# A change to a kernel

A Trainium2 kernel in Tile. Each change is traced through the code before it is run; then its result is given, and at the end why.

## The inputs

From the reference program:

~~~python
kernel_name = 'mk_conv_attn_hybrid_d2_conv_nchw256_99c4c0'
~~~

The reference program's inputs, by name, type and shape:

~~~text
x: float32 [2, 256, 48, 48]
L0_conv_Wq: float32 [256, 256]
L0_conv_bq: float32 [256]
L0_conv_Wk: float32 [256, 256]
L0_conv_bk: float32 [256]
L0_conv_Wv: float32 [256, 256]
L0_conv_bv: float32 [256]
L0_conv_Wp: float32 [64, 2]
L0_conv_bp: float32 [64]
L0_conv_Wfc: float32 [2304, 256]
L0_conv_w1: float32 [256, 1, 3, 3]
L0_conv_w2: float32 [256, 1, 3, 3]
L0_conv_rate1: float32 []
L0_conv_rate2: float32 []
L1_attn_W_in: float32 [1160, 256]
L1_attn_conv_w: float32 [640, 4]
L1_attn_conv_b: float32 [640]
L1_attn_dt_bias: float32 [8]
L1_attn_A_log: float32 [8]
L1_attn_Dp: float32 [8]
L1_attn_gnorm_w: float32 [512]
L1_attn_norm_w: float32 [256]
L1_attn_W_out: float32 [256, 512]
L1_ffn_Wg: float32 [256, 8]
L1_ffn_bg: float32 [8]
L1_ffn_W1: float32 [8, 256, 1024]
L1_ffn_b1: float32 [8, 1024]
L1_ffn_W2: float32 [8, 1024, 256]
L1_ffn_b2: float32 [8, 256]
~~~

## The kernel

This version passes the check below. Parts that the changes do not touch are left out, as marked.

~~~python
from contextlib import ExitStack
import numpy as np
import concourse.bass as bass
import concourse.tile as tile
from concourse import mybir
from concourse._compat import with_exitstack
F32 = mybir.dt.float32
AF = mybir.ActivationFunctionType
ALU = mybir.AluOpType
AX = mybir.AxisListType
P = 128
B, C, H, W = 2, 256, 48, 48
N = H * W
NH = C // P
HD = 64
PAD = 3
HP = H + 2 * PAD
QR, QC = 8, 16
KR, KC = QR + 2 * PAD, QC + 2 * PAD
NKEY = KR * KC
KCH = ((0, 5), (5, 5), (10, 4))
NRB, NCB = H // QR, W // QC
NATT = 3
NEG = -3.0e38
DI, DS, SH = 512, 64, 8
CONV = DI + 2 * DS
NM = CONV // P
DPROJ = 2 * DI + 2 * DS + SH
NJ = 3
TB = NJ * P
NBLK = N // TB
E, HID = 8, 1024
NHC = HID // P
F32_EPS = float(np.finfo(np.float32).eps)
_VEC = {}
_n = 0
for _name, _k in (
    ("bq", NH), ("bk", NH), ("bp", 1), ("w1", NH * 9), ("w2", NH * 9), ("norm_w", NH),
    ("gnorm_w", DI // P), ("conv_w", NM * 4), ("conv_b", NM), ("b1", E * NHC),
):
    _VEC[_name] = (_n, _n + _k)
    _n += _k
NVEC = _n
_ROW = {}
_n = 0
for _name, _k in (
    ("bv", C), ("dt_bias", SH), ("A_log", SH), ("Dp", SH), ("bg", E), ("rate1", 1), ("rate2", 1),
):
    _ROW[_name] = (_n, _n + _k)
    _n += _k
NROW = _n
_CST = {}
_n = 0
for _name, _k in (
    ("ident", P), ("le", P), ("gt", P), ("group", P), ("amask", NKEY), ("rank", E),
):
    _CST[_name] = (_n, _n + _k)
    _n += _k
NCST = _n
def bcast(ap, axis, shape):
    return ap.unsqueeze(axis).to_broadcast(shape)
def together(*streams):
    streams = list(streams)
    while streams:
        for s in list(streams):
            if next(s, StopIteration) is StopIteration:
                streams.remove(s)
        yield
def interleave(*streams):
    for _ in together(*streams):
        pass
class Kernel:
    def __init__(self, ctx, tc, ins, out):
        self.ctx, self.tc, self.nc = ctx, tc, tc.nc
        self.ins, self.out = ins, out
    def pool(self, name, bufs, ctx=None, **kw):
        return (ctx or self.ctx).enter_context(self.tc.tile_pool(name=name, bufs=bufs, **kw))
    def bank(self):
        return self.ps.tile([P, 512], F32, tag="bank", name="bank")
    def banks(self):
        return self.ps2.tile([P, 2, 512], F32, tag="banks", name="banks")
    def setup(self):
        nc, ins = self.nc, self.ins
        self.ps = self.pool("ps", 4, space=bass.MemoryType.PSUM)
        self.ps2 = self.pool("ps2", 2, space=bass.MemoryType.PSUM)
        self.const = const = self.pool("const", 1)
        self.small = self.pool("small", 4)
        cst = const.tile([P, NCST], F32, name="cst")
        nc.sync.dma_start(cst, ins["cst"])
        vec = const.tile([P, NVEC], F32, name="vec")
        nc.sync.dma_start(vec, ins["vec"])
        row = const.tile([P, NROW], F32, name="row")
        nc.sync.dma_start(row, ins["row"].to_broadcast([P, NROW]))
        self.c = {k: cst[:, a:b] for k, (a, b) in _CST.items()}
        self.v = {k: vec[:, a:b] for k, (a, b) in _VEC.items()}
        self.r = {k: row[:, a:b] for k, (a, b) in _ROW.items()}
        self.ident = self.c["ident"]
        self.half = const.tile([P, 8], F32, name="half")
        nc.vector.memset(self.half, -0.5)
        self.ones = const.tile([P, DS], F32, name="ones")
        nc.vector.memset(self.ones, 1.0)
    def rsqrt(self, out, in_, eps, scale=1.0):
        nc = self.nc
        k = in_.shape[-1]
        t = self.small.tile([P, k], F32, tag=f"rs{k}", name="rs")
        nc.vector.tensor_scalar(t, in_, scale, eps, ALU.mult, ALU.add)
        nc.gpsimd.tensor_tensor(out, t, self.half[:, :k], ALU.pow)
    def layer0(self, ctx):
        nc, ins, v, r = self.nc, self.ins, self.v, self.r
        wts = self.pool("l0w", 1, ctx)
        self.xpp = self.pool("xpp", 1, ctx)
        self.att = self.pool("att", NATT, ctx)
        w = {}
        for k in ("Wq", "Wk", "Wv"):
            w[k] = wts.tile([P, NH, C], F32, name=k)
            nc.scalar.dma_start(w[k], ins[k].rearrange("(h p) o -> p h o", p=P))
        wp = wts.tile([2, P], F32, name="wp")
        nc.scalar.dma_start(wp, ins["Wp"])
        pos = self.xpp.tile([2, HP, HP], F32, tag="kp0", name="pos")
        nc.scalar.dma_start(pos, ins["pos"].rearrange("a (r c) -> a r c", r=HP))
        bq8 = wts.tile([P, NH], F32, name="bq8")
        nc.vector.tensor_scalar(bq8, v["bq"], HD ** -0.5, None, ALU.mult)
        bkp = wts.tile([P, NH], F32, name="bkp")
        nc.vector.tensor_scalar(bkp, v["bk"], v["bp"], None, ALU.add)
        w2r = wts.tile([P, NH * 9], F32, name="w2r")
        nc.vector.tensor_scalar(w2r, v["w2"], r["rate2"], None, ALU.mult)
        pe = wts.tile([P, HP, HP], F32, name="pe")
        for g in range(6):
            ps = self.bank()
            nc.tensor.matmul(ps[:, : 9 * HP], lhsT=wp, rhs=pos[:, 9 * g : 9 * g + 9, :], start=True, stop=True)
            nc.scalar.copy(pe[:, 9 * g : 9 * g + 9, :], ps[:, : 9 * HP].rearrange("p (r c) -> p r c", r=9))
        self.l0 = dict(w, bq8=bq8, bkp=bkp, w2r=w2r, pe=pe)
        for b in range(B):
            self.layer0_image(b)
            if b == 0:
                self.scale_weights()
    def group_norm(self, b, h):
        nc = self.nc
        x = self.x[b][:, h, :]
        st = self.small.tile([P, 6, 6], F32, tag="gst", name="gst")
        for i in range(6):
            nc.vector.bn_stats(st[:, i, :], x[:, i * 384 : (i + 1) * 384])
        mv = self.small.tile([P, 2], F32, tag="gmv", name="gmv")
        nc.vector.bn_aggr(mv, st)
        ps = self.bank()
        nc.tensor.matmul(ps[:, 0:1], lhsT=self.c["group"], rhs=mv[:, 0:1], start=True, stop=True)
        mean = self.small.tile([P, 1], F32, tag="gmean", name="gmean")
        nc.vector.tensor_copy(mean, ps[:, 0:1])
        d = self.small.tile([P, 1], F32, tag="gd", name="gd")
        nc.vector.tensor_sub(d, mv[:, 0:1], mean)
        vd = self.small.tile([P, 1], F32, tag="gvd", name="gvd")
        nc.vector.scalar_tensor_tensor(vd, d, d, mv[:, 1:2], ALU.mult, ALU.add)
        ps = self.bank()
        nc.tensor.matmul(ps[:, 0:1], lhsT=self.c["group"], rhs=vd, start=True, stop=True)
        rstd = self.small.tile([P, 1], F32, tag="grstd", name="grstd")
        self.rsqrt(rstd, ps[:, 0:1], 1e-5)
        xp = self.xpp.tile([P, HP, HP], F32, tag=f"xp{h}", name=f"xp{h}")
# ... lines 158 to 170 left out
    def conv_steps(self, b, xp):
        nc = self.nc
        def taps(o, i, w, off, first):
            for k in sorted(range(9), key=lambda k: k != 4):
                di, dj = k // 3 - 1, k % 3 - 1
                r0, r1 = max(0, -di), min(H, H - di)
                c0, c1 = max(0, -dj), min(W, W - dj)
                src = i[:, off + r0 + di : off + r1 + di, off + c0 + dj : off + c1 + dj]
                dst = o[:, r0:r1, c0:c1]
                if first and k == 4:
                    nc.vector.tensor_scalar(dst, src, w[:, k : k + 1], None, ALU.mult)
                else:
                    nc.vector.scalar_tensor_tensor(dst, src, w[:, k : k + 1], dst, ALU.mult, ALU.add)
                if k not in (0, 4):
                    yield
        for h in range(NH):
            cols = slice(9 * h, 9 * h + 9)
            hid = self.att.tile([P, H, W], F32, tag="hid", name="hid", bufs=1)
            yield from taps(hid, xp[h], self.v["w1"][:, cols], PAD, True)
# ... lines 190 to 192 left out
    def layer0_image(self, b):
        nc, l0 = self.nc, self.l0
        xp = [self.group_norm(b, h) for h in range(NH)]
        q, kp = [], []
        for h in range(NH):
            qh = self.xpp.tile([P, NRB, NCB, QR * QC], F32, tag=f"q{h}", name=f"q{h}")
# ... lines 199 to 213 left out
            kh = self.xpp.tile([P, HP, HP], F32, tag=f"kp{h}", name=f"kp{h}")
# ... lines 215 to 227 left out
        def blocks(first):
            for i in range(first, NRB * NCB, NATT):
                yield from self.attend(b, i // NCB, i % NCB, xp, q, kp)
        interleave(*[blocks(i) for i in range(NATT)], self.conv_steps(b, xp))
    def attend(self, b, rb, cb, xp, q, kp):
        nc, l0, att = self.nc, self.l0, self.att
        r0, c0 = rb * QR, cb * QC
        win = att.tile([P, NH, NKEY], F32, tag="win", name="win")
# ... lines 236 to 239 left out
        val = att.tile([P, len(KCH), C], F32, tag="val", name="val")
# ... lines 241 to 249 left out
        prob = att.tile([P, 4, NKEY], F32, tag="prob", name="prob")
        top = self.small.tile([P, 4], F32, tag="top", name="top")
# ... lines 252 to 265 left out
        ntop = self.small.tile([P, 4], F32, tag="ntop", name="ntop")
        nc.vector.tensor_scalar(ntop, top, -1.0, None, ALU.mult)
        den = self.small.tile([P, 4], F32, tag="den", name="den")
# ... lines 269 to 272 left out
        rden = self.small.tile([P, 4], F32, tag="rden", name="rden")
# ... lines 274 to 278 left out
        for h in range(NH):
            pt = att.tile([P, 2, len(KCH), P], F32, tag="pt", name="pt")
# ... lines 281 to 287 left out
            nc.scalar.copy(
                pt[:full, :, :2, :].rearrange("p j i q -> p j (i q)"), ps[:full, :, : 2 * P],
            )
            nc.scalar.copy(pt[:last, :, 2, :], ps[:last, :, 2 * P : 3 * P])
            yield
            po = self.bank()
            for j in range(2):
                a = 2 * h + j
                for i, (kr, nr) in enumerate(KCH):
                    nk = nr * KC
                    nc.tensor.matmul(
                        po[j * HD : (j + 1) * HD, :P], lhsT=val[:nk, i, a * HD : (a + 1) * HD], rhs=pt[:nk, j, i, :],
                        start=i == 0, stop=i == len(KCH) - 1,
                    )
            x = self.x[b][:, h, :].rearrange("p (r c) -> p r c", r=H)[:, r0 : r0 + QR, c0 : c0 + QC]
            nc.vector.tensor_tensor(x, po[:, :P].rearrange("p (r c) -> p r c", r=QR), x, ALU.add)
    def mamba(self, ctx):
        self.m = self.pool("m", 2, ctx)
        self.state, self.halo = {}, {}
        interleave(*[self.mamba_image(b) for b in range(B)])
    def mamba_weights(self):
        nc, ins, r = self.nc, self.ins, self.r
        wts = self.pool("l1w", 1)
        win = wts.tile([P, NH, DPROJ], F32, name="win")
        nc.sync.dma_start(win, ins["W_in"].rearrange("(h p) o -> p h o", p=P))
        wout = wts.tile([P, DI // P, C], F32, name="wout")
        nc.sync.dma_start(wout, ins["W_out"].rearrange("(h p) o -> p h o", p=P))
        wg = wts.tile([P, NH, E], F32, name="wg")
        nc.sync.dma_start(wg, ins["Wg"].rearrange("(h p) o -> p h o", p=P))
        b2 = wts.tile([E, C], F32, name="b2")
        nc.sync.dma_start(b2, ins["b2"])
        na = wts.tile([P, SH], F32, name="na")
        nc.scalar.activation(na, r["A_log"], AF.Exp)
        nc.vector.tensor_scalar(na, na, -1.0, None, ALU.mult)
        self.l1 = dict(win=win, wout=wout, wg=wg, b2=b2, na=na)
    def scale_weights(self):
        nc, l1, v = self.nc, self.l1, self.v
        for name, norm, n in (("win", "norm_w", NH), ("wout", "gnorm_w", DI // P)):
            for k in range(n):
                w = l1[name][:, k, :]
                nc.gpsimd.tensor_scalar(w, w, v[norm][:, k : k + 1], None, ALU.mult)
    def transposes(self, out, pieces, engine=None):
        nc = self.nc
        ps = self.bank()
        n = 0
        for piece in pieces:
            k = piece.shape[0]
            nc.tensor.transpose(ps[: piece.shape[-1], n : n + k], piece, self.ident[:k, :k])
            n += k
        (engine or nc.scalar.copy)(out, ps[:, :n])
    def halves(self, ap):
        return ap.rearrange("p (k q) -> p k q", k=NH)
    def residual(self, g, j):
        b, blk = divmod(g, NBLK)
        return self.x[b][:, :, blk * TB + j * P : blk * TB + (j + 1) * P]
    def layer_norm(self, t, eps):
        nc, small, nj = self.nc, self.small, len(t)
        st = small.tile([P, nj, 6], F32, tag=f"lst{nj}", name="lst")
        mv = small.tile([P, nj, 2], F32, tag=f"lmv{nj}", name="lmv")
        for j in range(nj):
            nc.vector.bn_stats(st[:, j, :], t[j])
            nc.vector.bn_aggr(mv[:, j, :], st[:, j, :])
        rstd = small.tile([P, nj], F32, tag=f"lrs{nj}", name="lrs")
        self.rsqrt(rstd, mv[:, :, 1], eps)
        return mv, rstd
    def project(self, ps, lhs, rhs):
        for k in range(NH):
            self.nc.tensor.matmul(ps, lhsT=lhs(k), rhs=rhs(k), start=k == 0, stop=k == NH - 1)
    def mamba_image(self, b):
        tail = iter(())
        for blk in range(NBLK):
            block = {}
            yield from together(self.mamba_front(b, blk, block), tail)
            tail = iter(())
            for j in range(NJ):
                yield from together(self.scan_chunk(b, blk, j, block), tail)
                tail = self.mamba_tail(b * NBLK + blk, j, block)
        yield from tail
    def mamba_front(self, b, blk, block):
        nc, l1, small = self.nc, self.l1, self.small
        t0 = blk * TB
        win = l1["win"]
        t = self.m.tile([P, NJ, C], F32, tag="al", name="t")
# ... lines 371 to 374 left out
        ms = small.tile([P, NJ], F32, tag="ms", name="ms")
        nc.vector.tensor_mul(ms, rs, rs)
        nc.vector.tensor_mul(ms, ms, mv[:, :, 1])
        rr = small.tile([P, NJ], F32, tag="rr", name="rr")
        self.rsqrt(rr, ms, F32_EPS)
        u = self.m.tile([P, NJ, C], F32, tag="mt", name="u")
# ... lines 381 to 391 left out
        xn = self.m.tile([P, NH, TB], F32, tag="xn", name="xn")
# ... lines 393 to 395 left out
        raw = self.m.tile([P, NM, TB + 3], F32, tag="raw", name="raw")
# ... lines 397 to 404 left out
        self.halo[b] = small.tile([P, NM, 3], F32, tag=f"halo{b}", name="halo", bufs=2)
        nc.vector.tensor_copy(self.halo[b], raw[:, :, TB : TB + 3])
        yield
        xc = self.m.tile([P, NM, TB], F32, tag="xc", name="xc")
# ... lines 409 to 419 left out
        ct = self.m.tile([DS, TB], F32, tag="ct", name="ct")
        nc.sync.dma_start(ct, xc[DS:P, NM - 1, :])
        z = self.m.tile([P, NJ, DI], F32, tag="z", name="z")
# ... lines 423 to 429 left out
        dt = small.tile([P, NJ, SH], F32, tag="dt", name="dt")
        nc.vector.tensor_tensor(
            dt, pd[:, : NJ * SH].rearrange("p (j s) -> p j s", j=NJ), bcast(self.r["dt_bias"], 1, [P, NJ, SH]), ALU.add
        )
        self.softplus(dt)
        a = small.tile([P, NJ, SH], F32, tag="a", name="a")
        nc.vector.tensor_tensor(a, dt, bcast(l1["na"], 1, [P, NJ, SH]), ALU.mult)
        lg = small.tile([P, NJ, E], F32, tag="lg", name="lg")
        block.update(xc=xc, bt=bt, ct=ct, z=z, dt=dt, a=a, lg=lg)
    def mamba_tail(self, g, j, block):
        nc, l1, small, lg, y = self.nc, self.l1, self.small, block["lg"], block["y", j]
        sq = self.m.tile([P, DI], F32, tag="yi", name="sq")
        ss = small.tile([P, 1], F32, tag="ss", name="ss")
        nc.scalar.activation(sq, y, AF.Square, accum_out=ss)
        rg = small.tile([P, 1], F32, tag="rg", name="rg")
        self.rsqrt(rg, ss, 1e-5, 1.0 / DI)
        yield
        yt = self.m.tile([P, DI // P, P], F32, tag="yt", name="yt")
        self.transposes(
            yt.rearrange("p k q -> p (k q)"), [y[:, k * P : (k + 1) * P] for k in range(DI // P)]
        )
        yield
        ps = self.bank()
        for k in range(DI // P):
            nc.tensor.matmul(
                ps[:, :C], lhsT=yt[:, k, :], rhs=l1["wout"][:, k, :], start=k == 0, stop=k == DI // P - 1
            )
        hj = self.residual(g, j)
        nc.vector.scalar_tensor_tensor(hj, self.halves(ps[:, :C]), rg, hj, ALU.mult, ALU.add)
        mv2, rs2 = self.layer_norm([hj], 1e-5)
        u2 = self.m.tile([P, C], F32, tag="yt", name="u2")
        nc.vector.tensor_scalar(self.halves(u2), hj, mv2[:, 0, 0:1], rs2, ALU.subtract, ALU.mult)
        yield
        u2t = self.u2t[g][:, :, j * P : (j + 1) * P]
        ps = self.bank()
        for k in range(NH):
            nc.tensor.transpose(ps[:, k * P : (k + 1) * P], u2[:, k * P : (k + 1) * P], self.ident)
        nc.scalar.copy(u2t, ps[:, :C].rearrange("p (k q) -> p k q", k=NH))
        yield
        ps = self.bank()
        self.project(ps[:, :E], lambda k: u2t[:, k, :], lambda k: l1["wg"][:, k, :])
        nc.vector.tensor_tensor(lg[:, j, :], ps[:, :E], self.r["bg"], ALU.add)
        if j == NJ - 1:
            self.gate(g, lg)
    def softplus(self, x):
        nc, small = self.nc, self.small
        e, w, c = (small.tile([P, NJ, SH], F32, tag=f"sp{k}", name=f"sp{k}") for k in range(3))
        nc.vector.tensor_scalar(e, x, -1.0, None, ALU.mult)
        nc.vector.tensor_tensor(e, e, x, ALU.min)
        nc.scalar.activation(e, e, AF.Exp)
        nc.vector.tensor_scalar(w, e, 1.0, None, ALU.add)
        nc.vector.tensor_scalar(c, w, -1.0, None, ALU.add)
        nc.vector.tensor_sub(c, e, c)
        nc.vector.reciprocal(e, w)
        nc.vector.tensor_mul(c, c, e)
        nc.scalar.activation(w, w, AF.Ln)
        nc.vector.tensor_add(w, w, c)
        nc.vector.scalar_tensor_tensor(x, x, 0.0, w, ALU.max, ALU.add)
    def scan_chunk(self, b, blk, j, block):
        xc, bt, ct, dt, a = (block[k] for k in ("xc", "bt", "ct", "dt", "a"))
        first = blk == 0 and j == 0
        nc, small, le, gt = self.nc, self.small, self.c["le"], self.c["gt"]
        cols = slice(j * P, (j + 1) * P)
        aj, dtj = a[:, j, :], dt[:, j, :]
        hp = lambda ap: ap.rearrange("p (s q) -> p s q", s=SH)
        al = self.m.tile([P, SH, P], F32, tag="al", name="al")
        nc.gpsimd.tensor_tensor(al, bcast(le, 1, [P, SH, P]), bcast(aj, 2, [P, SH, P]), ALU.mult)
        pg = self.bank()
        nc.tensor.matmul(pg[:, 0:P], lhsT=bt[:, cols], rhs=ct[:, cols], start=True, stop=True)
        nc.tensor.matmul(pg[:, P : P + SH], lhsT=le, rhs=aj, start=True, stop=True)
        nc.tensor.matmul(pg[:, P + SH : P + 2 * SH], lhsT=gt, rhs=aj, start=True, stop=True)
        nc.tensor.matmul(pg[:DS, P + 2 * SH : P + 3 * SH], lhsT=self.ones, rhs=aj, start=True, stop=True)
        nc.tensor.transpose(pg[:, 256 : 256 + DS], bt[:, cols], self.ident[:DS, :DS])
        gm = self.m.tile([P, P], F32, tag="gm", name="gm")
        nc.vector.tensor_tensor(gm, pg[:, 0:P], le, ALU.mult)
        ex = small.tile([P, 2 * SH], F32, tag="ex", name="ex")
        nc.scalar.activation(ex, pg[:, P : P + 2 * SH], AF.Exp)
        et = small.tile([DS, SH], F32, tag="et", name="et")
        nc.scalar.activation(et, pg[:DS, P + 2 * SH : P + 3 * SH], AF.Exp)
        btt = self.m.tile([P, DS], F32, tag="btt", name="btt")
        nc.scalar.copy(btt, pg[:, 256 : 256 + DS])
        xt = self.m.tile([P, DI], F32, tag="xt", name="xt")
        self.transposes(xt, [xc[:, k, cols] for k in range(DI // P)])
        xd = self.m.tile([P, DI], F32, tag="xd", name="xd")
        nc.vector.tensor_tensor(hp(xd), hp(xt), bcast(dtj, 2, [P, SH, HD]), ALU.mult)
        xw = self.m.tile([P, DI], F32, tag="xw", name="xw")
        nc.gpsimd.tensor_tensor(hp(xw), hp(xd), bcast(ex[:, SH:], 2, [P, SH, HD]), ALU.mult)
        yield
        pd = self.banks()
        for k in range(2):
            nc.tensor.matmul(
                pd[:, k, :], lhsT=gt, rhs=al[:, 4 * k : 4 * k + 4, :].rearrange("p s t -> p (s t)"),
                start=True, stop=True,
            )
        mt = self.m.tile([P, SH, P], F32, tag="mt", name="mt")
        nc.scalar.activation(mt.rearrange("p s t -> p (s t)"), pd.rearrange("p k t -> p (k t)"), AF.Exp)
        nc.vector.tensor_tensor(mt, mt, bcast(gm, 1, [P, SH, P]), ALU.mult)
        y = self.m.tile([P, DI], F32, tag="y", name="y", bufs=4)
        nc.gpsimd.tensor_tensor(hp(y), hp(xt), bcast(self.r["Dp"], 2, [P, SH, HD]), ALU.mult)
        yield
        old = self.state.get(b)
        if not first:
            ps = self.bank()
            nc.tensor.matmul(ps, lhsT=ct[:, cols], rhs=old, start=True, stop=True)
            yi = self.m.tile([P, DI], F32, tag="yi", name="yi")
            nc.vector.tensor_tensor(hp(yi), hp(ps), bcast(ex[:, :SH], 2, [P, SH, HD]), ALU.mult)
            nc.gpsimd.tensor_add(y, y, yi)
        pst = self.bank()
        nc.tensor.matmul(pst[:DS, :], lhsT=btt, rhs=xw, start=True, stop=True)
        state = self.state[b] = small.tile([DS, DI], F32, tag=f"state{b}", name="state", bufs=2)
        if first:
            nc.vector.tensor_copy(state, pst[:DS, :])
        else:
            nc.vector.tensor_tensor(hp(state), hp(old), bcast(et, 2, [DS, SH, HD]), ALU.mult)
            nc.vector.tensor_add(state, pst[:DS, :], state)
        yield
        py = self.bank()
        for s in range(SH):
            nc.tensor.matmul(
                py[:, s * HD : (s + 1) * HD], lhsT=mt[:, s, :], rhs=xd[:, s * HD : (s + 1) * HD], start=True, stop=True
            )
        nc.vector.tensor_add(y, py, y)
        nc.gpsimd.tensor_mul(y, y, block["z"][:, j, :])
        block["y", j] = y
    def gate(self, g, lg):
        nc, small = self.nc, self.small
        shape = [P, NJ, E]
        rank = bcast(self.c["rank"], 1, shape)
        def first_max(name, x):
            top = small.tile([P, NJ], F32, tag=f"top{name}", name="top")
            nc.vector.tensor_reduce(top, x, AX.X, ALU.max)
            oh = small.tile(shape, F32, tag=f"oh{name}", name="oh")
            nc.vector.tensor_tensor(oh, x, bcast(top, 2, shape), ALU.is_equal)
            nc.vector.tensor_tensor(oh, oh, rank, ALU.mult)
            pick = small.tile([P, NJ], F32, tag=f"pick{name}", name="pick")
            nc.vector.tensor_reduce(pick, oh, AX.X, ALU.max)
            nc.vector.tensor_tensor(oh, rank, bcast(pick, 2, shape), ALU.is_equal)
            return top, oh
        top1, oh1 = first_max("1", lg)
        rest = small.tile(shape, F32, tag="rest", name="rest")
        nc.vector.scalar_tensor_tensor(rest, oh1, NEG, lg, ALU.mult, ALU.add)
        top2, oh2 = first_max("2", rest)
        e = small.tile([P, NJ], F32, tag="ge", name="ge")
        nc.vector.tensor_sub(e, top2, top1)
        nc.scalar.activation(e, e, AF.Exp)
        s = small.tile([P, NJ], F32, tag="gs", name="gs")
        nc.vector.tensor_scalar(s, e, 1.0, None, ALU.add)
        nc.vector.reciprocal(s, s)
        w = self.w[g]
        nc.vector.tensor_tensor(oh2, oh2, bcast(e, 2, shape), ALU.mult)
        nc.vector.tensor_add(w, oh1, oh2)
        nc.vector.tensor_tensor(w, w, bcast(s, 2, shape), ALU.mult)
        for j in range(NJ):
            ps = self.bank()
            nc.tensor.transpose(ps[:E, 0:P], w[:, j, :], self.ident)
            wt = small.tile([E, P], F32, tag="wt", name="wt")
            nc.scalar.copy(wt, ps[:E, 0:P])
            ps = self.bank()
            nc.tensor.matmul(ps[:, :C], lhsT=wt, rhs=self.l1["b2"], start=True, stop=True)
            hj = self.residual(g, j)
            nc.vector.tensor_add(hj, self.halves(ps[:, :C]), hj)
    def experts(self, ctx):
        nc, ins = self.nc, self.ins
        wp = self.pool("ew", 2, ctx)
        hp = self.pool("eh", 2, ctx)
        for e in range(E):
            w1 = wp.tile([P, NH, HID], F32, tag="w1", name="w1")
            nc.sync.dma_start(w1, ins["W1"][e].rearrange("(k p) o -> p k o", p=P))
            w2 = wp.tile([P, NHC, C], F32, tag="w2", name="w2")
            nc.scalar.dma_start(w2, ins["W2"][e].rearrange("(k p) o -> p k o", p=P))
            for g in range(B * NBLK):
                hid = hp.tile([P, NHC, TB], F32, tag="hid", name="hid")
                for c in range(NHC):
                    ps = self.bank()
                    for k in range(NH):
                        nc.tensor.matmul(
                            ps[:, :TB], lhsT=w1[:, k, c * P : (c + 1) * P], rhs=self.u2t[g][:, k, :],
                            start=k == 0, stop=k == NH - 1,
                        )
                    nc.scalar.activation(
                        hid[:, c, :], ps[:, :TB], AF.Gelu, bias=self.v["b1"][:, e * NHC + c : e * NHC + c + 1]
                    )
                for j in range(NJ):
                    po = self.ps2.tile([P, 2, 512], F32, tag="banks", name="po")[:, 0, :C]
                    for c in range(NHC):
                        nc.tensor.matmul(
                            po, lhsT=hid[:, c, j * P : (j + 1) * P], rhs=w2[:, c, :], start=c == 0, stop=c == NHC - 1
                        )
                    hj = self.residual(g, j)
                    nc.vector.scalar_tensor_tensor(hj, self.halves(po), self.w[g][:, j, e : e + 1], hj, ALU.mult, ALU.add)
                if e == E - 1:
                    self.store(hp, g)
    def store(self, pool, g):
        b, blk = divmod(g, NBLK)
        for k in range(NH):
            o = pool.tile([P, TB], F32, tag="o", name="o")
            self.transposes(o, [self.residual(g, j)[:, k, :] for j in range(NJ)], self.nc.vector.tensor_copy)
            self.nc.sync.dma_start(self.out[b, k * P : (k + 1) * P, blk * TB : (blk + 1) * TB], o)
    def run(self):
        nc = self.nc
        self.setup()
        xpool = self.pool("x", 1)
        self.x = [xpool.tile([P, NH, N], F32, name=f"x{b}") for b in range(B)]
        for b in range(B):
            for h in range(NH):
                nc.sync.dma_start(self.x[b][:, h, :], self.ins["x"][b, h * P : (h + 1) * P, :])
        self.mamba_weights()
        with ExitStack() as l0:
            self.layer0(l0)
        up = self.pool("u2t", 1)
        self.u2t = [up.tile([P, NH, TB], F32, name=f"u2t{g}") for g in range(B * NBLK)]
        self.w = [up.tile([P, NJ, E], F32, name=f"w{g}") for g in range(B * NBLK)]
        with ExitStack() as l1:
            self.mamba(l1)
        with ExitStack() as ffn:
            self.experts(ffn)
@with_exitstack
def tile_kernel(ctx, tc, ins, out):
    Kernel(ctx, tc, ins, out).run()
def _constants():
    i = np.arange(P)
    le = (i[:, None] <= i[None, :]).astype(np.float32)
    group = np.where(i[:, None] // 8 == i[None, :] // 8, np.float32(1 / 8), np.float32(0)).astype(np.float32)
    q, key = np.arange(QR * QC), np.arange(NKEY)
    dr = key[None, :] // KC - q[:, None] // QC
    dc = key[None, :] % KC - q[:, None] % QC
    near = (dr >= 0) & (dr <= 2 * PAD) & (dc >= 0) & (dc <= 2 * PAD)
    amask = np.where(near, np.float32(0), np.float32(NEG))
    rank = np.tile(np.arange(E, 0, -1, dtype=np.float32), (P, 1))
    parts = {"ident": np.eye(P, dtype=np.float32), "le": le, "gt": np.ascontiguousarray(1 - le), "group": group,
             "amask": amask, "rank": rank}
    cst = np.concatenate([parts[k] for k in _CST], axis=1).astype(np.float32)
    lin = np.linspace(-1.0, 1.0, W, dtype=np.float32)
    loc = np.stack([np.tile(lin[None, :], (H, 1)), np.tile(lin[:, None], (1, W))])
    pos = np.pad(loc, ((0, 0), (PAD, PAD), (PAD, PAD)), mode="reflect").reshape(2, HP * HP)
    return {"cst": cst, "pos": np.ascontiguousarray(pos)}
def _arrays(i):
    i = {k: np.asarray(a) for k, a in i.items()}
    l0 = lambda k: i["L0_conv_" + k]
    at = lambda k: i["L1_attn_" + k]
    ff = lambda k: i["L1_ffn_" + k]
    cols = lambda a: a.reshape(-1, P).T
    taps = lambda a, k: a.reshape(-1, P, k).transpose(1, 0, 2).reshape(P, -1)
    vec = {
        "bq": cols(l0("bq")), "bk": cols(l0("bk")), "bp": cols(np.tile(l0("bp"), 2)),
        "w1": taps(l0("w1"), 9), "w2": taps(l0("w2"), 9), "norm_w": cols(at("norm_w")),
        "gnorm_w": cols(at("gnorm_w")), "conv_w": taps(at("conv_w"), 4), "conv_b": cols(at("conv_b")),
        "b1": cols(ff("b1")),
    }
    row = {
        "bv": l0("bv"), "dt_bias": at("dt_bias"), "A_log": at("A_log"), "Dp": at("Dp"), "bg": ff("bg"),
        "rate1": l0("rate1").reshape(1), "rate2": l0("rate2").reshape(1),
    }
    out = {
        "x": i["x"].reshape(B, C, N),
        "Wq": l0("Wq").T, "Wk": l0("Wk").T, "Wv": l0("Wv").T,
        "Wp": np.tile(l0("Wp").T, (1, 2)),
        "W_in": at("W_in").T, "W_out": at("W_out").T,
        "Wg": ff("Wg"), "W1": ff("W1"), "W2": ff("W2"), "b2": ff("b2"),
        "vec": np.concatenate([vec[k] for k in _VEC], axis=1),
        "row": np.concatenate([row[k] for k in _ROW])[None, :],
        **_constants(),
    }
    return {k: np.ascontiguousarray(a) for k, a in out.items()}
def kernel(**inputs):
    import concourse.bacc as bacc
    from concourse.bass_utils import run_bass_kernel_spmd
    arrays = _arrays(inputs)
    nc = bacc.Bacc("TRN2", target_bir_lowering=False, num_devices=1)
    ins = {
        k: nc.dram_tensor(f"in_{k}", a.shape, mybir.dt.from_np(a.dtype), kind="ExternalInput").ap()
        for k, a in arrays.items()
    }
    out = nc.dram_tensor("out", (B, C, N), F32, kind="ExternalOutput").ap()
    with tile.TileContext(nc) as tc:
        tile_kernel(tc, ins, out)
    r = run_bass_kernel_spmd(nc, [{f"in_{k}": a for k, a in arrays.items()}], core_ids=[0])
    return r.results[0]["out"].reshape(B, C, H, W)
~~~

## The check

Each version is built for the chip and then run in the instruction-level simulator with its race detector on. The run must end, and the outputs must be finite and agree with the reference within bounds. A version can fail by a data race, a semaphore race, a deadlock, NaN or inf, wrong values, a read of memory that it has not written, or a refusal by the build. The simulator fills memory that was never written with NaN and refuses most reads of bytes that still belong to an earlier tile. Tile gives a tile its slot at its first write; tiles of one tag take their slots in the order in which the code first writes them, while other ready work may be reordered; a deadlock over slots is found when the kernel is built.

## Change 1, to the kernel above

~~~diff
--- before.py
+++ after.py
@@ -5,6 +5,7 @@
 from concourse import mybir
 from concourse._compat import with_exitstack
 F32 = mybir.dt.float32
+I32 = mybir.dt.int32
 AF = mybir.ActivationFunctionType
 ALU = mybir.AluOpType
 AX = mybir.AxisListType
@@ -31,12 +32,17 @@
 NBLK = N // TB
 E, HID = 8, 1024
 NHC = HID // P
+TR = 256
+CAP = B * N
+NT = 2 * B * N // TR + E - 1
+NROWS = E * CAP + (E - 1) * TR
+WCOL = NH * HID + NHC * C + NHC + C
 F32_EPS = float(np.finfo(np.float32).eps)
 _VEC = {}
 _n = 0
 for _name, _k in (
     ("bq", NH), ("bk", NH), ("bp", 1), ("w1", NH * 9), ("w2", NH * 9), ("norm_w", NH),
-    ("gnorm_w", DI // P), ("conv_w", NM * 4), ("conv_b", NM), ("b1", E * NHC),
+    ("gnorm_w", DI // P), ("conv_w", NM * 4), ("conv_b", NM),
 ):
     _VEC[_name] = (_n, _n + _k)
     _n += _k
@@ -53,6 +59,7 @@
 _n = 0
 for _name, _k in (
     ("ident", P), ("le", P), ("gt", P), ("group", P), ("amask", NKEY), ("rank", E),
+    ("base", E), ("thr", CAP // TR), ("tri", E * E), ("tid", NT),
 ):
     _CST[_name] = (_n, _n + _k)
     _n += _k
@@ -97,7 +104,7 @@
         self.ident = self.c["ident"]
         self.half = const.tile([P, 8], F32, name="half")
         nc.vector.memset(self.half, -0.5)
-        self.ones = const.tile([P, DS], F32, name="ones")
+        self.ones = const.tile([P, P], F32, name="ones")
         nc.vector.memset(self.ones, 1.0)
     def rsqrt(self, out, in_, eps, scale=1.0):
         nc = self.nc
@@ -314,12 +321,10 @@
         nc.sync.dma_start(wout, ins["W_out"].rearrange("(h p) o -> p h o", p=P))
         wg = wts.tile([P, NH, E], F32, name="wg")
         nc.sync.dma_start(wg, ins["Wg"].rearrange("(h p) o -> p h o", p=P))
-        b2 = wts.tile([E, C], F32, name="b2")
-        nc.sync.dma_start(b2, ins["b2"])
         na = wts.tile([P, SH], F32, name="na")
         nc.scalar.activation(na, r["A_log"], AF.Exp)
         nc.vector.tensor_scalar(na, na, -1.0, None, ALU.mult)
-        self.l1 = dict(win=win, wout=wout, wg=wg, b2=b2, na=na)
+        self.l1 = dict(win=win, wout=wout, wg=wg, na=na)
     def scale_weights(self):
         nc, l1, v = self.nc, self.l1, self.v
         for name, norm, n in (("win", "norm_w", NH), ("wout", "gnorm_w", DI // P)):
@@ -457,10 +462,11 @@
         hj = self.residual(g, j)
         nc.vector.scalar_tensor_tensor(hj, self.halves(ps[:, :C]), rg, hj, ALU.mult, ALU.add)
         mv2, rs2 = self.layer_norm([hj], 1e-5)
-        u2 = self.m.tile([P, C], F32, tag="yt", name="u2")
+        u2 = self.m.tile([P, C], F32, tag="u2", name="u2", bufs=2 * NJ + 2)
+        block["u2", j] = u2
         nc.vector.tensor_scalar(self.halves(u2), hj, mv2[:, 0, 0:1], rs2, ALU.subtract, ALU.mult)
         yield
-        u2t = self.u2t[g][:, :, j * P : (j + 1) * P]
+        u2t = self.m.tile([P, NH, P], F32, tag="u2t", name="u2t")
         ps = self.bank()
         for k in range(NH):
             nc.tensor.transpose(ps[:, k * P : (k + 1) * P], u2[:, k * P : (k + 1) * P], self.ident)
@@ -470,7 +476,7 @@
         self.project(ps[:, :E], lambda k: u2t[:, k, :], lambda k: l1["wg"][:, k, :])
         nc.vector.tensor_tensor(lg[:, j, :], ps[:, :E], self.r["bg"], ALU.add)
         if j == NJ - 1:
-            self.gate(g, lg)
+            self.gate(g, lg, [block["u2", i] for i in range(NJ)])
     def softplus(self, x):
         nc, small = self.nc, self.small
         e, w, c = (small.tile([P, NJ, SH], F32, tag=f"sp{k}", name=f"sp{k}") for k in range(3))
@@ -498,7 +504,7 @@
         nc.tensor.matmul(pg[:, 0:P], lhsT=bt[:, cols], rhs=ct[:, cols], start=True, stop=True)
         nc.tensor.matmul(pg[:, P : P + SH], lhsT=le, rhs=aj, start=True, stop=True)
         nc.tensor.matmul(pg[:, P + SH : P + 2 * SH], lhsT=gt, rhs=aj, start=True, stop=True)
-        nc.tensor.matmul(pg[:DS, P + 2 * SH : P + 3 * SH], lhsT=self.ones, rhs=aj, start=True, stop=True)
+        nc.tensor.matmul(pg[:DS, P + 2 * SH : P + 3 * SH], lhsT=self.ones[:, :DS], rhs=aj, start=True, stop=True)
         nc.tensor.transpose(pg[:, 256 : 256 + DS], bt[:, cols], self.ident[:DS, :DS])
         gm = self.m.tile([P, P], F32, tag="gm", name="gm")
         nc.vector.tensor_tensor(gm, pg[:, 0:P], le, ALU.mult)
@@ -551,7 +557,7 @@
         nc.vector.tensor_add(y, py, y)
         nc.gpsimd.tensor_mul(y, y, block["z"][:, j, :])
         block["y", j] = y
-    def gate(self, g, lg):
+    def gate(self, g, lg, u2):
         nc, small = self.nc, self.small
         shape = [P, NJ, E]
         rank = bcast(self.c["rank"], 1, shape)
@@ -569,61 +575,132 @@
         rest = small.tile(shape, F32, tag="rest", name="rest")
         nc.vector.scalar_tensor_tensor(rest, oh1, NEG, lg, ALU.mult, ALU.add)
         top2, oh2 = first_max("2", rest)
-        e = small.tile([P, NJ], F32, tag="ge", name="ge")
-        nc.vector.tensor_sub(e, top2, top1)
-        nc.scalar.activation(e, e, AF.Exp)
-        s = small.tile([P, NJ], F32, tag="gs", name="gs")
-        nc.vector.tensor_scalar(s, e, 1.0, None, ALU.add)
-        nc.vector.reciprocal(s, s)
         w = self.w[g]
-        nc.vector.tensor_tensor(oh2, oh2, bcast(e, 2, shape), ALU.mult)
-        nc.vector.tensor_add(w, oh1, oh2)
-        nc.vector.tensor_tensor(w, w, bcast(s, 2, shape), ALU.mult)
+        nc.vector.tensor_sub(w[:, :, 1], top2, top1)
+        nc.scalar.activation(w[:, :, 1], w[:, :, 1], AF.Exp)
+        nc.vector.tensor_scalar(w[:, :, 0], w[:, :, 1], 1.0, None, ALU.add)
+        nc.vector.reciprocal(w[:, :, 0], w[:, :, 0])
+        nc.vector.tensor_mul(w[:, :, 1], w[:, :, 1], w[:, :, 0])
+        cnt = small.tile(shape, F32, tag="cnt", name="cnt")
+        nc.vector.tensor_add(cnt, oh1, oh2)
+        ps = self.bank()
+        flat = cnt.rearrange("p j e -> p (j e)")
+        nc.tensor.matmul(ps[:, 0 : NJ * E], lhsT=self.c["le"], rhs=flat, start=True, stop=True)
+        nc.tensor.matmul(ps[:, NJ * E : 2 * NJ * E], lhsT=self.ones, rhs=flat, start=True, stop=True)
+        place = small.tile(shape, F32, tag="place", name="place")
         for j in range(NJ):
-            ps = self.bank()
-            nc.tensor.transpose(ps[:E, 0:P], w[:, j, :], self.ident)
-            wt = small.tile([E, P], F32, tag="wt", name="wt")
-            nc.scalar.copy(wt, ps[:E, 0:P])
-            ps = self.bank()
-            nc.tensor.matmul(ps[:, :C], lhsT=wt, rhs=self.l1["b2"], start=True, stop=True)
-            hj = self.residual(g, j)
-            nc.vector.tensor_add(hj, self.halves(ps[:, :C]), hj)
+            nc.vector.tensor_add(place[:, j, :], ps[:, j * E : (j + 1) * E], self.taken)
+            nc.vector.tensor_add(self.taken, ps[:, (NJ + j) * E : (NJ + j + 1) * E], self.taken)
+        rowf = small.tile([P, NJ, 2], F32, tag="rowf", name="rowf")
+        for k, oh in enumerate((oh1, oh2)):
+            nc.vector.tensor_tensor(oh, oh, place, ALU.mult)
+            nc.vector.tensor_reduce(rowf[:, :, k], oh, AX.X, ALU.add)
+        rows = self.rows[g]
+        nc.vector.tensor_copy(rows, rowf)
+        for j in range(NJ):
+            for k in range(2):
+                nc.gpsimd.indirect_dma_start(
+                    self.xs, bass.IndirectOffsetOnAxis(ap=rows[:, j, k : k + 1], axis=0), u2[j], None
+                )
+    def plan(self):
+        nc, small = self.nc, self.small
+        n, k, tri, tid = P, CAP // TR, self.c["tri"], self.c["tid"]
+        rows = small.tile([n, E], F32, tag="prows", name="prows", bufs=1)
+        nc.vector.tensor_sub(rows, self.taken, self.c["base"])
+        full = small.tile([n, E, k], F32, tag="pfull", name="pfull", bufs=1)
+        nc.vector.tensor_tensor(full, bcast(rows, 2, [n, E, k]), bcast(self.c["thr"], 1, [n, E, k]), ALU.is_gt)
+        tiles = small.tile([n, E], F32, tag="ptiles", name="ptiles", bufs=1)
+        nc.vector.tensor_reduce(tiles, full, AX.X, ALU.add)
+        sums = small.tile([n, E, E], F32, tag="psums", name="psums", bufs=1)
+        nc.vector.tensor_tensor(sums, bcast(tiles, 1, [n, E, E]), tri.rearrange("p (a b) -> p a b", a=E), ALU.mult)
+        end = small.tile([n, E], F32, tag="pend", name="pend", bufs=1)
+        nc.vector.tensor_reduce(end, sums, AX.X, ALU.add)
+        shape = [n, NT, E]
+        done = small.tile(shape, F32, tag="pdone", name="pdone", bufs=1)
+        nc.vector.tensor_tensor(done, bcast(tid, 2, shape), bcast(end, 1, shape), ALU.is_ge)
+        which = small.tile([n, NT], F32, tag="pwhich", name="pwhich", bufs=1)
+        nc.vector.tensor_reduce(which, done, AX.X, ALU.add)
+        nc.vector.tensor_tensor(done, done, bcast(end, 1, shape), ALU.mult)
+        begin = small.tile([n, NT], F32, tag="pbegin", name="pbegin", bufs=1)
+        nc.vector.tensor_reduce(begin, done, AX.X, ALU.max)
+        nc.vector.tensor_sub(begin, tid, begin)
+        nc.vector.tensor_scalar(begin, begin, float(TR), None, ALU.mult)
+        nc.vector.scalar_tensor_tensor(begin, which, float(CAP), begin, ALU.mult, ALU.add)
+        nc.vector.tensor_scalar(which, which, float(E - 1), float(P), ALU.min, ALU.mult)
+        where = small.tile([n, 2, NT], I32, tag="pwhere", name="pwhere", bufs=1)
+        nc.vector.tensor_copy(where[:, 0, :], begin)
+        nc.vector.tensor_copy(where[:, 1, :], which)
+        return where
+    def value(self, ap, engines, most):
+        loads, v = self.nc.values_load_multi_w_load_instructions(
+            ap, engines, min_val=0, max_val=most, bass_reorder=False,
+            skip_runtime_bounds_check_because="plan() computes it from counts that sum to 2 B N",
+        )
+        for i in loads:
+            self.tc.keep_in_program_order(i)
+        return v[0]
     def experts(self, ctx):
         nc, ins = self.nc, self.ins
         wp = self.pool("ew", 2, ctx)
         hp = self.pool("eh", 2, ctx)
-        for e in range(E):
-            w1 = wp.tile([P, NH, HID], F32, tag="w1", name="w1")
-            nc.sync.dma_start(w1, ins["W1"][e].rearrange("(k p) o -> p k o", p=P))
-            w2 = wp.tile([P, NHC, C], F32, tag="w2", name="w2")
-            nc.scalar.dma_start(w2, ins["W2"][e].rearrange("(k p) o -> p k o", p=P))
-            for g in range(B * NBLK):
-                hid = hp.tile([P, NHC, TB], F32, tag="hid", name="hid")
+        where = self.plan()
+        sp = [mybir.EngineType.SP]
+        def fetch(i):
+            row = self.value(where[0:1, 0, i : i + 1], sp, NROWS - TR)
+            part = self.value(where[0:1, 1, i : i + 1], sp, (E - 1) * P)
+            x = hp.tile([P, TR // P, C], F32, tag="ex", name="ex")
+            nc.sync.dma_start(x, self.xs[bass.ds(row, TR), :].rearrange("(j p) c -> p j c", p=P))
+            wt = wp.tile([P, WCOL], F32, tag="wt", name="wt")
+            self.tc.keep_in_program_order(nc.sync.dma_start(wt, ins["We"][bass.ds(part, P), :]))
+            return row, x, wt
+        fetched = [fetch(i) for i in range(2)]
+        for i in range(NT):
+            row, x, wt = fetched[i]
+            w1 = wt[:, : NH * HID].rearrange("p (k o) -> p k o", k=NH)
+            w2 = wt[:, NH * HID : NH * HID + NHC * C].rearrange("p (k o) -> p k o", k=NHC)
+            b1, b2 = wt[:, WCOL - C - NHC : WCOL - C], wt[:, WCOL - C :]
+            xt = hp.tile([P, NH, TR], F32, tag="ext", name="ext")
+            self.transposes(
+                xt.rearrange("p k q -> p (k q)"),
+                [x[:, j, k * P : (k + 1) * P] for k in range(NH) for j in range(TR // P)], nc.vector.tensor_copy,
+            )
+            hid = hp.tile([P, NHC, TR], F32, tag="hid", name="hid")
+            for c in range(NHC):
+                ps = self.bank()
+                for k in range(NH):
+                    nc.tensor.matmul(
+                        ps[:, :TR], lhsT=w1[:, k, c * P : (c + 1) * P], rhs=xt[:, k, :],
+                        start=k == 0, stop=k == NH - 1,
+                    )
+                nc.scalar.activation(hid[:, c, :], ps[:, :TR], AF.Gelu, bias=b1[:, c : c + 1])
+            y = hp.tile([P, TR // P, C], F32, tag="ey", name="ey")
+            for j in range(TR // P):
+                po = self.ps2.tile([P, 2, 512], F32, tag="banks", name="po")[:, 0, :C]
                 for c in range(NHC):
-                    ps = self.bank()
-                    for k in range(NH):
-                        nc.tensor.matmul(
-                            ps[:, :TB], lhsT=w1[:, k, c * P : (c + 1) * P], rhs=self.u2t[g][:, k, :],
-                            start=k == 0, stop=k == NH - 1,
-                        )
-                    nc.scalar.activation(
-                        hid[:, c, :], ps[:, :TB], AF.Gelu, bias=self.v["b1"][:, e * NHC + c : e * NHC + c + 1]
+                    nc.tensor.matmul(
+                        po, lhsT=hid[:, c, j * P : (j + 1) * P], rhs=w2[:, c, :], start=c == 0, stop=c == NHC - 1
                     )
-                for j in range(NJ):
-                    po = self.ps2.tile([P, 2, 512], F32, tag="banks", name="po")[:, 0, :C]
-                    for c in range(NHC):
-                        nc.tensor.matmul(
-                            po, lhsT=hid[:, c, j * P : (j + 1) * P], rhs=w2[:, c, :], start=c == 0, stop=c == NHC - 1
-                        )
-                    hj = self.residual(g, j)
-                    nc.vector.scalar_tensor_tensor(hj, self.halves(po), self.w[g][:, j, e : e + 1], hj, ALU.mult, ALU.add)
-                if e == E - 1:
-                    self.store(hp, g)
+                nc.vector.tensor_add(y[:, j, :], po, b2)
+            nc.sync.dma_start(self.ys[bass.ds(row, TR), :].rearrange("(j p) c -> p j c", p=P), y)
+            if i + 2 < NT:
+                fetched.append(fetch(i + 2))
+        for g in range(B * NBLK):
+            for j in range(NJ):
+                hj = self.residual(g, j)
+                for k in range(2):
+                    yk = hp.tile([P, C], F32, tag="yk", name="yk", bufs=8)
+                    nc.gpsimd.indirect_dma_start(
+                        yk, None, self.ys, bass.IndirectOffsetOnAxis(ap=self.rows[g][:, j, k : k + 1], axis=0)
+                    )
+                    nc.vector.scalar_tensor_tensor(
+                        hj, self.halves(yk), self.w[g][:, j, k : k + 1], hj, ALU.mult, ALU.add
+                    )
+            self.store(hp, g)
     def store(self, pool, g):
         b, blk = divmod(g, NBLK)
         for k in range(NH):
-            o = pool.tile([P, TB], F32, tag="o", name="o")
-            self.transposes(o, [self.residual(g, j)[:, k, :] for j in range(NJ)], self.nc.vector.tensor_copy)
+            o = pool.tile([P, TB], F32, tag="o", name="o", bufs=4)
+            self.transposes(o, [self.residual(g, j)[:, k, :] for j in range(NJ)])
             self.nc.sync.dma_start(self.out[b, k * P : (k + 1) * P, blk * TB : (blk + 1) * TB], o)
     def run(self):
         nc = self.nc
@@ -634,11 +711,22 @@
             for h in range(NH):
                 nc.sync.dma_start(self.x[b][:, h, :], self.ins["x"][b, h * P : (h + 1) * P, :])
         self.mamba_weights()
+        self.xs = nc.dram_tensor("xs", (NROWS, C), F32).ap()
+        self.ys = nc.dram_tensor("ys", (NROWS, C), F32).ap()
         with ExitStack() as l0:
+            z, n = NROWS * C // P // 256, 32
+            zero = self.pool("zero", 1, l0).tile([P, z], F32, name="zero")
+            nc.gpsimd.memset(zero, 0.0)
+            for table in (self.xs, self.ys):
+                flat = table.rearrange("(p r) c -> p (r c)", p=P).rearrange("p (a n z) -> a p n z", n=n, z=z)
+                for a in range(256 // n):
+                    nc.sync.dma_start(flat[a], bcast(zero, 1, [P, n, z]))
             self.layer0(l0)
-        up = self.pool("u2t", 1)
-        self.u2t = [up.tile([P, NH, TB], F32, name=f"u2t{g}") for g in range(B * NBLK)]
-        self.w = [up.tile([P, NJ, E], F32, name=f"w{g}") for g in range(B * NBLK)]
+        up = self.pool("route", 1)
+        self.w = [up.tile([P, NJ, 2], F32, name=f"w{g}") for g in range(B * NBLK)]
+        self.rows = [up.tile([P, NJ, 2], I32, name=f"rows{g}") for g in range(B * NBLK)]
+        self.taken = up.tile([P, E], F32, name="taken")
+        nc.vector.tensor_copy(self.taken, self.c["base"])
         with ExitStack() as l1:
             self.mamba(l1)
         with ExitStack() as ffn:
@@ -657,7 +745,11 @@
     amask = np.where(near, np.float32(0), np.float32(NEG))
     rank = np.tile(np.arange(E, 0, -1, dtype=np.float32), (P, 1))
     parts = {"ident": np.eye(P, dtype=np.float32), "le": le, "gt": np.ascontiguousarray(1 - le), "group": group,
-             "amask": amask, "rank": rank}
+             "amask": amask, "rank": rank,
+             "base": np.tile(np.arange(E, dtype=np.float32) * CAP - 1, (P, 1)),
+             "thr": np.tile(np.arange(CAP // TR, dtype=np.float32) * TR, (P, 1)),
+             "tri": np.tile(np.tril(np.ones((E, E), np.float32)).reshape(1, -1), (P, 1)),
+             "tid": np.tile(np.arange(NT, dtype=np.float32), (P, 1))}
     cst = np.concatenate([parts[k] for k in _CST], axis=1).astype(np.float32)
     lin = np.linspace(-1.0, 1.0, W, dtype=np.float32)
     loc = np.stack([np.tile(lin[None, :], (H, 1)), np.tile(lin[:, None], (1, W))])
@@ -674,8 +766,11 @@
         "bq": cols(l0("bq")), "bk": cols(l0("bk")), "bp": cols(np.tile(l0("bp"), 2)),
         "w1": taps(l0("w1"), 9), "w2": taps(l0("w2"), 9), "norm_w": cols(at("norm_w")),
         "gnorm_w": cols(at("gnorm_w")), "conv_w": taps(at("conv_w"), 4), "conv_b": cols(at("conv_b")),
-        "b1": cols(ff("b1")),
     }
+    rows = lambda a: a.reshape(E, -1, P, a.shape[-1]).transpose(0, 2, 1, 3).reshape(E, P, -1)
+    experts = np.concatenate(
+        [rows(ff("W1")), rows(ff("W2")), ff("b1").reshape(E, NHC, P).transpose(0, 2, 1),
+         np.broadcast_to(ff("b2")[:, None, :], (E, P, C))], axis=2)
     row = {
         "bv": l0("bv"), "dt_bias": at("dt_bias"), "A_log": at("A_log"), "Dp": at("Dp"), "bg": ff("bg"),
         "rate1": l0("rate1").reshape(1), "rate2": l0("rate2").reshape(1),
@@ -685,7 +780,7 @@
         "Wq": l0("Wq").T, "Wk": l0("Wk").T, "Wv": l0("Wv").T,
         "Wp": np.tile(l0("Wp").T, (1, 2)),
         "W_in": at("W_in").T, "W_out": at("W_out").T,
-        "Wg": ff("Wg"), "W1": ff("W1"), "W2": ff("W2"), "b2": ff("b2"),
+        "Wg": ff("Wg"), "We": experts.reshape(E * P, WCOL),
         "vec": np.concatenate([vec[k] for k in _VEC], axis=1),
         "row": np.concatenate([row[k] for k in _ROW])[None, :],
         **_constants(),
~~~

### Trace

1. The diff, hunk by hunk.
- Constants: `TR`=256, `CAP`=4608, `NT`=36+7=43, `NROWS`=36864+1792=38656, `WCOL`=2048+2048+8+256=4360. `b1` leaves `_VEC`; `base`, `thr`, `tri`, `tid` (133 columns) join `_CST`.
- `ones` becomes [P,P]; `scan_chunk` slices it to `DS`. `b2` leaves `l1`.
- `mamba_tail`: `u2` gets tag `u2`, 8 bufs; `u2t` becomes an `m` tile.
- `gate`: weights in `w[g]` [P,NJ,2], counts, places, `rows[g]`, six scatters to `xs`.
- `plan`, `value`: tile table and register loads.
- `experts`: 43 tiles with dynamic loads, `ys` stores, then gathers. `store`: `o` 4 bufs, scalar copy.
- `run`: DRAM `xs`, `ys`, zero fill, route tiles. Host: packed `We`.

2. Are the host constants as wide as `_CST`? `base` is 8, `thr` is 4608/256=18, `tri` is 64, `tid` is 43, in the same key order by `for k in _CST`. `_VEC` and the `vec` dict both lose `b1`, and `self.v["b1"]` has no remaining use. `b2` has none either.

3. `We`: W1 [E,256,1024] becomes (E,2,P,1024), transposed to (E,P,2,1024), hence 2048 columns ordered (k o). W2 gives (E,P,8,256), b1 is (E,P,8), and b2 is 256 copied columns. The kernel views `wt[:, : NH * HID]`, the next 2048, then `WCOL - C - NHC : WCOL - C` = 4096:4104 and 4104:4360. The packing and slices agree.

4. Is all of `xs` and `ys` written before a read? Per partition there are 302*256=77312 elements; z=302, n=32, a=8, and 8*32*302=77312. The loop runs `range(256 // n)` = 8 times over both tables, from `zero`, which the memset fills. Full coverage therefore holds, padding rows included. With 128 as the leading dimension there are 16 engines, each with 8*32=256 data descriptors, far below the 65,535 that the Trainium skill gives under "DMA: Bandwidth & Descriptors".

5. `gate`, weights. `w[:, :, 1]` = top2-top1, then exp; `w[:, :, 0]` = 1/(1+e); `w[:, :, 1]` = e/(1+e). These are the former weights. Adding `b2` inside each `y` changes only rounding.

6. `gate`, places. `cnt` is oh1+oh2, taken before `oh` is overwritten. The `le` matmul gives sum over i<=m, an inclusive count; the `ones` matmul gives the total on every partition. Columns are 0:24 and 24:48. Both have start=True in one bank. The second clears bits of the first, but neither accumulates further, so the data stay, as the Trainium skill's "PSUM — Partial Sum Buffer" says that only bits are cleared. The j=0 total is at `(NJ + 0) * E`=24, j=2 at 40:48. Each add has a single PSUM input, the other being SBUF.
First trip: `taken` = e*4608-1, so the first token of expert e gets e*4608. The later j uses `taken` after the total is added. Values stay below 38656, exact in fp32, and the I32 copy is exact.

7. Could one scatter name a row twice? Within a scatter (fixed j,k) each partition is another token. Two tokens of one expert have inclusive counts that differ, and different experts have ranges CAP apart. An expert receives at most 4608 tokens, since oh1 and oh2 differ through `NEG`. The indices are unique, which answers the skill's warning on repeated scatter indices.

8. `u2` lifetime. One block of both images uses 6 tiles: three from each. `gate` at j=2 scatters from `block["u2", i]`, and 8 slots let two of the next block start. The ninth first write waits for an older scatter, whose inputs are earlier in program order: its logits need only earlier `u2` tiles. No cycle forms. `u2t` has 2 slots and its last reader, `project`, comes one yield after the write; `yt` now holds only `yt`.

9. `plan`. `rows` = taken-base, the counts. `full` counts thresholds 0,256,..,4352 strictly below the count: 0 gives 0 tiles, 1 gives 1, 256 gives 1, 257 gives 2, 4608 gives 18. `sums[a,b]` = tiles[b]*tril, so `end` is an inclusive prefix sum. `which` counts ends <= tid, and `begin` becomes the largest such end. For tid=0 with expert 0 nonempty: which 0, begin 0, row 0. An empty expert 0 has end 0 and is skipped, giving which>=1. Middle trip, if every expert has 5 tiles: tid=12 gives which=2, begin=10, row 2*4608+512. Rows use the unclamped `which`; clamping to 7 and multiplying by 128 follows.

10. Last trips and bounds. Sum of ceilings lies between 36 and 43 (remainders add at most 7 beyond 36, because the counts total 9216). With total 36, tid=42 gives 36864+6*256=38400, exactly `NROWS - TR`. The part is at most 896, and 896+128=1024 is the height of `We`. Spare tiles read zeroed rows and write distinct rows of `ys` no token gathers. Real tiles of distinct i have disjoint 256-row ranges; a partial tile ends by 4608 within its expert.

11. Compute of a tile. x rows map as (j p). Pieces run k outer, j inner, four 128 columns filling the 512-column bank; the output (k q) has q=j*128+p. `hid` [P,8,256] is 8 KiB; `po` takes c=0..7 with start and stop on the ends. `y` stores back with the same (j p) mapping. Operands are fp32, PSUM is read by vector and scalar only, and gpsimd sees only SBUF or DRAM.

12. Slots and registers. `fetch(0)` and `fetch(1)` fill both `ex` and both `wt` slots. After trip 0, `fetch(2)` needs wt slot 0, freed by trip 0's matmuls and bias reads, all earlier. The `ys` store of trip 0 is also coded before it. `keep_in_program_order` is called on the register loads and on the weight DMA; that likely keeps few `row` values pending. At i=41 and 42 no fetch occurs, so `fetched` has 43 entries. No wait points backward to later code.

13. Does order hold over DRAM? The chain is zero fill (SP), scatter (Pool), x load (SP), and likewise zero fill, `ys` store, gather. The Trainium skill ("DMA: Bandwidth & Descriptors") says neither queue nor engine orders these; only a completion semaphore does. The code names `self.xs` and `self.ys` directly in each DMA, so Tile sees the same tensor in write and read, and an indirect operand names the whole table. Its dependency tracking inserts those waits; the printed code has no manual semaphore. That plain DRAM tensors and dynamic slices are tracked is the remaining exposure.

14. Space. Twelve `u2t` tiles of 3 KiB leave (36 KiB). The mamba phase gains 8 KiB of `u2` and 2 KiB of `u2t`. Experts go from 60416 to 34880+16384+12288+8192+6144=77888 bytes, less than the 36 KiB freed. Layer 0 gains 1208 bytes of `zero`, 532 of constants and a little in `small`, against 1 KiB of `b2`; its total cannot be formed because attend, conv_steps, group_norm, layer0_image and mamba_front are partly left out. The growth is small.

15. Final gather: `rows[g]` and `w[g]` are written by each gate; `yk` has 8 slots, each freed by its add. `residual` no longer gets b2 in `gate`, and every k adds it once weighted. `store` follows all six adds of its g.

16. Weighing: indices, bounds, packing and slots all close. The riskiest new access is the dynamic read `self.xs[bass.ds(row, TR), :]` after scatters; it closes by the full zero fill over `(self.xs, self.ys)` and by both DMAs naming the same tensor. A race there or a refusal of the register loads is possible but nothing printed shows it. The forecast is a pass.

Verdict before the run: it passes the check (chance of passing: 77 in 100).

### Result

The version passed the check. It also gave the right result on a Trainium2 chip.

## Why change 1 passed

A near version produced NaN or inf:

~~~text
NonfiniteError: xs has 30208 nan elements, 46.09375%
~~~

From that version to this one:

~~~diff
--- before.py
+++ after.py
@@ -712,5 +712,14 @@
                 nc.sync.dma_start(self.x[b][:, h, :], self.ins["x"][b, h * P : (h + 1) * P, :])
         self.mamba_weights()
+        self.xs = nc.dram_tensor("xs", (NROWS, C), F32).ap()
+        self.ys = nc.dram_tensor("ys", (NROWS, C), F32).ap()
         with ExitStack() as l0:
+            z, n = NROWS * C // P // 256, 32
+            zero = self.pool("zero", 1, l0).tile([P, z], F32, name="zero")
+            nc.gpsimd.memset(zero, 0.0)
+            for table in (self.xs, self.ys):
+                flat = table.rearrange("(p r) c -> p (r c)", p=P).rearrange("p (a n z) -> a p n z", n=n, z=z)
+                for a in range(256 // n):
+                    nc.sync.dma_start(flat[a], bcast(zero, 1, [P, n, z]))
             self.layer0(l0)
         up = self.pool("route", 1)
@@ -719,6 +728,4 @@
         self.taken = up.tile([P, E], F32, name="taken")
         nc.vector.tensor_copy(self.taken, self.c["base"])
-        self.xs = nc.dram_tensor("xs", (NROWS, C), F32).ap()
-        self.ys = nc.dram_tensor("ys", (NROWS, C), F32).ap()
         with ExitStack() as l1:
             self.mamba(l1)
~~~

The easiest break is the read of whole 256-row tiles from a table that the scatters fill only row by row. `gate` writes just the rows that tokens chose, while `fetch` loads `self.xs[bass.ds(row, TR), :]` for a partly filled last tile of an expert and for spare tiles. What keeps this right is the fill, `nc.sync.dma_start(flat[a], bcast(zero, 1, [P, n, z]))`: 8 DMAs × 32 × 302 = 77312 elements on each of 128 partitions, which is all 38656 × 256 elements of each table.

The near version has no fill. Its message gives 30208 elements as 46.09375%, so the read covered 65536 = 256 × 256 elements, exactly one `x` tile. 30208 / 256 = 118 rows were unwritten and 138 written, which is likely a partly filled last tile. The rule comes from the check: memory never written holds NaN. Moving the two `dram_tensor` lines up only lets the fill stand in the scope of layer 0; their old place, ahead of `self.mamba(l1)`, was already before the scatters.

The valid rows hold because inclusive counts over `base` give distinct indices, and `plan` stays within `NROWS - TR` = 38400. For `ys`, every gathered row is also written by a tile's store; whether its fill is needed was not run.

The trace in hindsight. Step 4 decided it: the recount 302 × 256 = 77312 and 8 × 32 × 302 agree, and it says that padding rows are included. Step 10 adds that spare tiles read zeroed rows, and step 16 names the same read as the riskiest. The near run confirms that choice, although the trace did not single out the partly filled tile as an example. Step 13 guessed that Tile orders DMAs through plain DRAM tensors and dynamic slices; the pass under the race detector settles this for the simulator, and the right result on the chip agrees for that run. Step 14 words one comparison loosely: 77888 bytes is not less than 36 KiB, but the growth from 60416, which is 17472 bytes, is. It left the layer 0 space total open because of left-out lines; the accepted build settles it. The register loads doubted in step 16 were accepted too.

To carry over. When a dense loop is replaced by scatters into a DRAM table that is read back in fixed-size tiles, check that rows no scatter names, in partly filled and spare tiles, are written before the tile read.
